# A change to a kernel

A Trainium2 kernel in raw Bass. Each change is traced through the code before it is run; then its result is given, and at the end why.

## The inputs

From the reference program:

~~~python
kernel_name = 'mk_sandwich_d1_jaxref_r4_44d4f3'
~~~

The reference program's inputs, by name, type and shape:

~~~text
L0_attn_hidden_states: float32 [2, 1024, 512]
L0_attn_Wq: float32 [512, 512]
L0_attn_bq: float32 [512]
L0_attn_Wk: float32 [512, 512]
L0_attn_bk: float32 [512]
L0_attn_Wv: float32 [512, 512]
L0_attn_bv: float32 [512]
L0_ffn_Wg: float32 [512, 8]
L0_ffn_W1: float32 [8, 512, 704]
L0_ffn_W3: float32 [8, 512, 704]
L0_ffn_W2: float32 [8, 704, 512]
L0_ffn_sw1: float32 [512, 704]
L0_ffn_sw3: float32 [512, 704]
L0_ffn_sw2: float32 [704, 512]
~~~

## The kernel

This version passes the check below. Parts that the changes do not touch are left out, as marked.

~~~python
from contextlib import ExitStack
import concourse.bass as bass
from concourse import mybir
ALU = mybir.AluOpType
ACT = mybir.ActivationFunctionType
AXX = mybir.AxisListType.X
F32 = mybir.dt.float32
F32R = mybir.dt.float32r
BF16 = mybir.dt.bfloat16
U32 = mybir.dt.uint32
P = 128
T = 2048
SEQ = 1024
D = 512
HEADS = 16
HD = 32
NB = 8
E = 8
H = 704
CAP = 256
TOP = 62
EPS = 1e-5
SCALE = HD ** -0.5
FAR = 4096.0
FAR_ROW = 1048576.0
VW = HD + 2
OB = 64
class Mark:
    def __init__(self, sem, count):
        self.sem, self.count = sem, count
class Slot:
    def __init__(self, sem):
        self.sem, self.count = sem, 0
    def next(self):
        self.count += 16
        return Mark(self.sem, self.count)
class Ring:
    def __init__(self, bufs, slots=None, first=()):
        self.bufs, self.n = bufs, -1
        self.busy = [list(first) for _ in bufs]
        self.slots = slots
    def take(self, at=None):
        if at is None:
            self.n += 1
        i = self.n % len(self.bufs) if at is None else at
        free, self.busy[i] = self.busy[i], []
        return i, self.bufs[i], free
class Queues:
    def __init__(self, sems):
        self.q = {e: [] for e in ("pe", "dve", "act", "pool", "sp")}
        self.sem = sems
        self.count = {e: 0 for e in sems}
    def do(self, e, fn, after=(), mark=True):
        inc = None
        out = None
        if mark:
            self.count[e] += 1
            inc = (self.sem[e], 1)
            out = Mark(self.sem[e], self.count[e])
        self.q[e].append((tuple(after), fn, inc))
        return out
    def dma(self, e, slot, fn, after=()):
        m = slot.next()
        self.q[e].append((tuple(after), fn, (slot.sem, 16)))
        return m
    def emit(self, e, eng):
        reached = {}
        for after, fn, inc in self.q[e]:
# ... lines 69 to 79 left out
def sandwich(nc, x, wq, bq, wk, bk, wv, bv, wg, w1, w3, w2, s1, s3, s2, out):
    xf = x.rearrange("b t d -> (b t) d")
    outf = out.rearrange("b t d -> (b t) d")
    qd = nc.dram_tensor("scr_q", (2, D, T), F32, kind="Internal").ap()
    kd = nc.dram_tensor("scr_k", (2, D, T), F32, kind="Internal").ap()
    vd = nc.dram_tensor("scr_v", (T, HEADS * VW), F32, kind="Internal").ap()
    qtok = nc.dram_tensor("scr_qtok", (T, D), F32, kind="Internal").ap()
    ctxd = nc.dram_tensor("scr_ctx", (T, D), F32, kind="Internal").ap()
    x1d = nc.dram_tensor("scr_x1", (T, D), F32, kind="Internal").ap()
    shd = nc.dram_tensor("scr_sh", (T, D), F32, kind="Internal").ap()
    xdd = nc.dram_tensor("scr_xd", (E * CAP, D), F32, kind="Internal").ap()
    h2d = nc.dram_tensor("scr_h2", (T // 2, D), F32, kind="Internal").ap()
    oed = nc.dram_tensor("scr_oe", (E * CAP, D), F32, kind="Internal").ap()
    qrows = qtok.rearrange("t (h d) -> (t h) d", d=HD)
    crows = ctxd.rearrange("t (h d) -> (t h) d", d=HD)
    with ExitStack() as top:
        sems = {e: top.enter_context(nc.semaphore(f"s_{e}")) for e in ("pe", "dve", "act", "pool")}
        Q = Queues(sems)
        do, dma = Q.do, Q.dma
        names = iter(range(1000))
        def slot():
            return Slot(top.enter_context(nc.semaphore(f"d{next(names)}")))
        def sb(stack, name, shape, dt=F32):
            return stack.enter_context(nc.sbuf_tensor(name, shape, dt))
        banks = [top.enter_context(nc.psum_tensor(f"bank{i}", [P, 512], F32)) for i in range(4)]
        wide = top.enter_context(nc.psum_tensor("wide", [P, 1024], F32))
        wide2 = top.enter_context(nc.psum_tensor("wide2", [P, 1024], F32))
        banks += [wide2[:, 0:512], wide2[:, 512:1024]]
        def f(ap):
            return ap.bitcast(F32)
        def copy(e, dst, src, after):
            if e == "act":
                return do(e, lambda g: g.activation(dst, src, ACT.Copy), after)
            return do(e, lambda g: g.tensor_copy(dst, src), after)
        def tt(dst, a, b, op, after, e="dve"):
            return do(e, lambda g: g.tensor_tensor(dst, a, b, op), after)
        def ts(dst, a, s1_, s2_, op0, op1, after, e="dve"):
            if op1 is None:
                return do(e, lambda g: g.tensor_scalar(dst, a, s1_, None, op0), after)
            return do(e, lambda g: g.tensor_scalar(dst, a, s1_, s2_, op0, op1), after)
        def act(dst, src, fn, after, **kw):
            return do("act", lambda g: g.activation(dst, src, fn, **kw), after)
        def red(dst, src, op, after):
            return do("dve", lambda g: g.tensor_reduce(dst, src, AXX, op), after)
        def mm(ps, a, b, start, stop, after=(), mark=False):
            return do("pe", lambda g: g.matmul(ps, a, b, start=start, stop=stop, skip_group_check=True),
                      after, mark=mark)
        def tr(ps, a, idn, after=(), mark=False):
            return do("pe", lambda g: g.transpose(ps, a, idn), after, mark=mark)
        def split(hi, lo, src, e_hi, after):
            a = copy(e_hi, hi, src, after)
            b = tt(lo, src, f(hi), ALU.subtract, list(after) + [a])
            return [a, b]
# ... lines 133 to 140 left out
        FG = sb(top, "FG", [P, 16], U32)
        GK = sb(top, "GK", [P, 16])
        GC = sb(top, "GC", [P, 16, HD])
        ISC = sb(top, "ISC", [P, 2, 8], U32)
        rb = sb(top, "R13", [P, 4, 2 * H])
        r2 = sb(top, "R2", [P, 6, D])
        CXB = [sb(top, f"CX{i}", [P, D]) for i in range(3)]
        XXB = [sb(top, f"XX{i}", [P, D]) for i in range(5)]
        STC = Ring([sb(top, f"STC{i}", [P, 16]) for i in range(4)])
# ... lines 150 to 154 left out
        IG = sb(early, "IG", [P, 2, 8], U32)
        G = sb(early, "G", [P, 16, HD])
# ... lines 157 to 159 left out
        WQK = [[sb(early, f"W{a}{h}", [P, 4, D], F32R) for h in "HL"] for a in "QK"]
        MX = Ring([sb(early, f"MX{i}", [P, 72]) for i in range(4)])
        MR = Ring([sb(early, f"MR{i}", [NB, P], F32R) for i in range(4)])
        W_ = Ring([wide, wide2])
# ... lines 164 to 183 left out
        NRM = [sb(early, f"NRM{b}", [16, SEQ]) for b in range(2)]
        TV = [sb(early, f"TV{b}", [16, 64]) for b in range(2)]
        TI = [sb(early, f"TI{b}", [16, 64], U32) for b in range(2)]
        IDF = [sb(early, f"IDF{b}", [16, 64]) for b in range(2)]
        FD = [sb(early, f"FD{b}", [16, 2, 64]) for b in range(2)]
        FS = [sb(early, f"FS{b}", [16, 2, 64]) for b in range(2)]
        EQ = [sb(early, f"EQ{b}", [16, 2, 64]) for b in range(2)]
        RC = sb(early, "RC", [16, 2])
# ... lines 192 to 209 left out
        def load_bias():
            dma("sp", cs, lambda g: g.dma_start(bqk[:, 0, :], bq.rearrange("(c p) -> p c", p=P),
                                                allow_slow_non_contiguous=True))
            dma("sp", cs, lambda g: g.dma_start(bqk[:, 1, :], bk.rearrange("(c p) -> p c", p=P),
                                                allow_slow_non_contiguous=True))
            dma("sp", cs, lambda g: g.dma_start(bvb[:, :], bv.partition_broadcast(P)))
            dma("sp", cs, lambda g: g.dma_start(wgs[:, :, :], wg.rearrange("(k p) e -> p k e", p=P)))
        def norm_scale(src, st, after):
            a = do("dve", lambda g: g.bn_stats(st[:, 8:14], src), after)
            a = do("dve", lambda g: g.bn_aggr(st[:, 0:2], st[:, 8:14]), [a])
            a = ts(st[:, 3:4], st[:, 1:2], EPS, None, ALU.add, None, [a])
            return do("pool", lambda g: g.tensor_tensor(st[:, 2:3], st[:, 3:4], mhalf[:, :], ALU.pow), [a, m_half])
        def product3(ps, lh, ll, rh, rl, start, stop, after=(), mark=False):
            mm(ps, lh, rh, start, False, after)
            mm(ps, lh, rl, False, False)
            return mm(ps, ll, rh, False, stop, mark=mark)
        stores = []
        fence = []
        jobs = [(s1, s3, s2)] + [(w1[e], w3[e], w2[e]) for e in range(E)] + [(s1, s3, s2)]
        s13, sr2 = [slot() for _ in range(3)], [slot() for _ in range(3)]
        busy13, busy2 = [[] for _ in range(3)], [[] for _ in range(3)]
        m13, m2 = {}, {}
        def load_13(j, g):
            v1, v3 = [a.rearrange("(k p) n -> p k n", p=P) for a in jobs[j][0:2]]
            after, busy13[g] = busy13[g], []
            c0, c1 = 256 * g, min(256 * g + 256, H)
            dma("sp", s13[g], lambda e: e.dma_start(rb[:, :, c0:c1], v1[:, :, c0:c1]), after)
            if g == 2:
                dma("sp", s13[g], lambda e: e.dma_start(rb[:, :, H:H + 64], v3[:, :, 640:H]), after)
            c3 = min(c1, 640)
            m13[j, g] = dma("sp", s13[g], lambda e: e.dma_start(rb[:, :, H + 64 + c0:H + 64 + c3], v3[:, :, c0:c3]),
                            after)
        def load_2(j, g):
            a2_ = jobs[j][2]
            after, busy2[g] = busy2[g], []
            if g < 2:
                m2[j, g] = dma("sp", sr2[g], lambda e: e.dma_start(
                    r2[:, 2 * g:2 * g + 2, :], a2_[256 * g:256 * g + 256, :].rearrange("(m p) n -> p m n", p=P)), after)
                return
            dma("sp", sr2[g], lambda e: e.dma_start(r2[:, 4, :], a2_[512:640, :]), after)
            for r in (slice(0, 64), slice(64, P)):
                m2[j, g] = dma("sp", sr2[g], lambda e, r=r: e.dma_start(r2[r, 5, :], a2_[640:H, :]), after)
        QS = Ring(QS0, [slot() for _ in QS0])
        KS = Ring(KS0, [slot() for _ in KS0])
        VS = Ring(VS0, [slot() for _ in VS0])
        m_ig = {}
        gs_slots = [slot() for _ in range(4)]
        gm, m_gt = [], {}
        def gather_q(b, after):
            for g in range(8):
                i = 8 * b + g
                gm.append(dma("pool", gs_slots[i % 4], lambda e, g=g, i=i: e.indirect_dma_start(
                    out=G[:, i, :], out_offset=None, in_=qrows[0:(b + 1) * SEQ * HEADS, :],
                    in_offset=bass.IndirectOffsetOnAxis(ap=IG[:, b, g:g + 1], axis=0)),
                    list(after) + [m_ig[b]] + ([gm[i - 4]] if i >= 4 else [])))
        heads, vq = {}, {}
        def load_head(n, after=()):
            b, h = divmod(n, HEADS)
            toks = slice(b * SEQ, (b + 1) * SEQ)
            rows = slice(h * HD, (h + 1) * HD)
            qi, qb, qfree = QS.take()
            ki, kb, kfree = KS.take()
            for part, l in enumerate((0, 1, 1)):
                mq = dma("sp", QS.slots[qi], lambda g, part=part, l=l: g.dma_start(
                    f(qb[32 * part:32 * part + 32, :]), qd[l, rows, toks]), qfree + list(after))
            for part, l in enumerate((0, 1, 0)):
                mk = dma("sp", KS.slots[ki], lambda g, part=part, l=l: g.dma_start(
                    f(kb[32 * part:32 * part + 32, :]), kd[l, rows, toks]), kfree + list(after))
            heads[n] = dict(qi=qi, q=qb, ki=ki, k=kb, mq=mq, mk=mk)
        def load_v(m, after=()):
            b, q4 = divmod(m, 4)
            vi, vb, vfree = VS.take()
            t0 = b * SEQ
            fr = vfree + list(after)
            cols = slice(q4 * 4 * VW, (q4 + 1) * 4 * VW)
            s = VS.slots[vi]
            dma("sp", s, lambda g: g.dma_start(vb[0:64, 0, :], vd[t0:t0 + 64, cols]), fr)
            dma("sp", s, lambda g: g.dma_start(
                vb[:, 1:8, :], vd[t0 + 64:t0 + 960, cols].rearrange("(j p) c -> p j c", p=P)), fr)
            mv = dma("sp", s, lambda g: g.dma_start(vb[64:128, 8, :], vd[t0 + 960:t0 + SEQ, cols]), fr)
            vq[m] = dict(i=vi, v=vb, m=mv)
        row_slots = [slot() for _ in range(6)]
        def row_max(n, u, at=None):
            hd = heads[n]
            wi, wb, wfree = W_.take(at)
            if u == 0:
                hd["mi"], hd["mx"], hd["mfree"] = MX.take()
                hd["mfree"].append(m_mxz)
            mx, mfree = hd["mx"], hd["mfree"]
            for a in range(4):
                i = 4 * u + a
                lo, hi = max(0, 128 * i - 64), min(SEQ, 128 * i + 192)
                c0 = a * 256 + (64 if i == 0 else 0)
                m_s = mm(wb[:, c0:c0 + hi - lo], hd["q"][0:96, i * P:(i + 1) * P], hd["k"][0:96, lo:hi],
                         True, True, [hd["mq"], hd["mk"]] + wfree, mark=(a == 3))
            if u == 0:
                a1 = red(mx[:, 0:1], wb[:, 64:256], ALU.max, [m_s] + mfree)
                a2 = red(mx[:, 1:4], wb[:, 256:1024].rearrange("p (a c) -> p a c", a=3), ALU.max, [m_s])
            else:
                a1 = red(mx[:, 4:7], wb[:, 0:768].rearrange("p (a c) -> p a c", a=3), ALU.max, [m_s])
                a2 = red(mx[:, 7:8], wb[:, 768:960], ALU.max, [m_s])
            W_.busy[wi].append(a2)
            hd["m_mx"] = a2
        def row_shift(n, ring, at=None):
            hd = heads[n]
            ti, tb, tfree = ring.take(at)
            m_t = tr(tb[0:72, 0:P], hd["mx"][:, :], ident[:, :], [hd["m_mx"], m_id] + tfree, mark=True)
            MX.busy[hd["mi"]].append(m_t)
            ri, rw, rfree = MR.take()
            m_c = copy("act", rw[:, :], tb[0:NB, 0:P], [m_t] + rfree)
            ring.busy[ti].append(m_c)
            qb = hd["q"]
            hd["m_row"] = dma("sp", row_slots[hd["qi"]], lambda g: g.dma_start(
                f(qb[96:97, :]).rearrange("o (b q) -> o b q", q=P), f(rw[:, :])), [m_c])
            MR.busy[ri].append(hd["m_row"])
        with ExitStack() as st:
            xr = Ring([r2[:, i, :] for i in range(4)], [slot() for _ in range(4)])
            zt = r2[:, 4, :]
            WHL = WQK + [[sb(st, f"WV{h}", [P, 4, D], F32R) for h in "HL"]]
# ... lines 329 to 331 left out
            HT = Ring([sb(st, f"HT{i}", [P, 2, 4, 512], F32R) for i in range(2)])
# ... lines 333 to 345 left out
            def load_x(t):
                i, b, free = xr.take()
                m = dma("sp", xr.slots[i], lambda g: g.dma_start(b[:, :], xf[t * P:(t + 1) * P, :]), free)
                xload.append((i, b, m))
            wload = []
            def load_w(w, parts):
                i, b, free = wraw.take()
                v = w.rearrange("(k p) n -> p k n", p=P)
                for c in range(0, D, D // parts):
                    m = dma("sp", wraw.slots[i], lambda g, c=c: g.dma_start(
                        b[:, :, c:c + D // parts], v[:, :, c:c + D // parts]), free)
                wload.append((i, b, m))
# ... lines 358 to 365 left out
            def split_w(n, c):
                i, b, m = wload[n]
                cc = slice(c * P, (c + 1) * P)
                s = split(WHL[n][0][:, :, cc], WHL[n][1][:, :, cc], b[:, :, cc], "act", [m])
                wraw.busy[i] += s
                m_w[n, c] = s
# ... lines 372 to 376 left out
            def ln_mean(t):
                i, xb, m = xload[t]
                si, sbuf, sfree = stt.take()
                ln[t] = dict(si=si, s=sbuf, m_r=norm_scale(xb[:, :], sbuf, [m] + sfree))
            def ln_norm(t):
                i, xb, m = xload[t]
                d = ln[t]
                sbuf = d["s"]
                d["hi"], hb, hfree = hn.take()
                m_h = ts(hb[:, :], xb[:, :], sbuf[:, 0:1], sbuf[:, 2:3], ALU.subtract, ALU.mult, [d["m_r"]] + hfree)
                d["h"], d["m_h"] = hb, m_h
                xr.busy[i].append(m_h)
                stt.busy[d["si"]].append(m_h)
                if t + 4 < 16:
                    load_x(t + 4)
# ... lines 392 to 407 left out
            def ln_work():
                n = tick_a[0]
                tick_a[0] += 1
                for back, fn in ((2, ln_turn), (1, ln_norm), (0, ln_mean)):
                    if 0 <= n - back < 16:
                        fn(n - back)
            def proj_group(g4):
# ... lines 415 to 419 left out
                def norms(c, i32, qb, m_q):
                    sqi, sq_, sqfree = sqr.take()
                    m_sq = act(sq_[:, :], qb[:, :], ACT.Square, [m_q] + sqfree)
                    def run():
                        m_n = mm(ps_n[0:16, :], sel[:, c, :], sq_[:, :], c == 0, c == 3,
                                 [m_sq, m_sel] + (m_nrm[-1:] if c == 0 else []), mark=True)
                        sqr.busy[sqi].append(m_n)
                        if c == 3:
                            m_nrm.append(copy("act", NRM[b][:, (g4 % 2) * 512:(g4 % 2 + 1) * 512],
                                              ps_n[0:16, :], [m_n]))
                    return run
# ... lines 431 to 447 left out
                for n in range(2):
                    for c in range(4):
                        pi, pb, pfree = pj.take()
                        cc = slice(c * P, (c + 1) * P)
                        for k in range(4):
                            m_p = product3(pb[:, :], WHL[n][0][:, k, cc], WHL[n][1][:, k, cc],
                                           HTb[:, 0, k, :], HTb[:, 1, k, :], k == 0, k == 3,
                                           pfree + ready + m_w[n, c], mark=(k == 3))
                        r32 = q32 if n == 0 else kv32
                        i32, qb, qfree = r32.take()
                        m_q = act(qb[:, :], pb[:, :], ACT.Identity, [m_p, m_bias] + qfree,
                                  bias=bqk[:, n, c:c + 1])
                        pj.busy[pi].append(m_q)
# ... lines 461 to 463 left out
                        dst = (qd if n == 0 else kd)[:, c * P:(c + 1) * P, tok:tok + 512]
                        m_s = dma("sp", hl.slots[li], lambda g, dst=dst, lb=lb: g.dma_start(
                            dst.rearrange("l p t -> p l t"), f(lb[:, :, :])), s)
                        hl.busy[li].append(m_s)
# ... lines 468 to 476 left out
                        if g4 == 0:
                            split_w(n + 1, c)
                            if n == 0 and c == 0:
                                load_w(wv, 1)
                        if n == 1 and c == 3 and g4 == 0:
                            m_wg.extend(split(wghl[:, :, 0, :], wghl[:, :, 1, :], wgs[:, :, :], "dve", [m_bias]))
                            stores.append(dma("sp", zs, lambda g: g.dma_start(
                                xdd.rearrange("(i p) d -> p i d", p=P),
                                zt[:, :].unsqueeze(1).broadcast_to([P, 16, D])), [k0]))
                        if c % 2 == 1:
                            ln_work()
                        topk_step(12 * g4 + 4 * n + c)
                        if g4 == 3 and n == 0 and c == 1:
                            load_head(0, kv_b0)
                            load_head(1, kv_b0)
                            load_v(0, kv_b0)
                for j in range(4):
                    pi, pb, pfree = pj.take()
                    for k in range(4):
                        m_p = product3(pb[:, :], HTb[:, 0, k, j * P:(j + 1) * P], HTb[:, 1, k, j * P:(j + 1) * P],
                                       WHL[2][0][:, k, :], WHL[2][1][:, k, :], k == 0, k == 3,
                                       pfree + ready + m_w[2, 3], mark=(k == 3))
                    while late:
                        late.pop(0)()
                    vi, vb, vfree = vtr.take()
                    m_v = tt(vb[:, :, 0:HD], pb[:, :].rearrange("p (h d) -> p h d", d=HD),
                             bvb[:, :].rearrange("p (h d) -> p h d", d=HD), ALU.add, [m_p, m_bias] + vfree)
                    pj.busy[pi].append(m_v)
                    topk_step(12 * g4 + 8 + j)
                    dst = vd[tok + j * P:tok + (j + 1) * P, :]
                    m_s = dma("sp", vtr.slots[vi], lambda g, dst=dst, vb=vb: g.dma_start(
                        dst, vb[:, :, :].rearrange("p h d -> p (h d)")), [m_v, m_vone])
                    vtr.busy[vi].append(m_s)
                    vstore.append(m_s)
                    if g4 == 3:
                        if j == 3:
                            fence_ps.extend([m_p, m_v, Q_last(Q, "act")])
                        first_maxima(j)
                HT.busy[hti].append(m_p)
            def first_maxima(j):
                if j == 0:
                    m_last = Q_last(Q, "pe")
                    W_.busy[:] = [qtp.busy[0] + m_nrm[-1:], tp.busy[0] + tp.busy[1]]
                    for r, w in ((QS, WQK[0][0]), (KS, WQK[1][0])):
                        for h in range(2):
                            r.bufs.append(w[0:97, 2 * h:2 * h + 2, :].rearrange("p k n -> p (k n)"))
                            r.busy.append([m_last])
                            r.slots.append(slot())
                    for i in (2, 3):
                        m_krow.append(do("pool", lambda g, b=KS.bufs[i]: g.memset(f(b[96:97, :]), -1.0),
                                         [m_last, Q_last(Q, "pool")]))
                    load_head(2, kv_b0)
                    load_head(3, kv_b0)
                if j == 2:
                    row_shift(0, W_, 0)
                row_max(j // 2, j % 2, 1 - j % 2)
            tk = [{} for _ in range(2)]
            def topk_round(b, r):
                N_, V_, I_ = NRM[b], TV[b], TI[b]
                prev = [tk[b]["m"]] if r else list(m_nrm[2 * b:2 * b + 2])
                v8 = V_[:, 8 * r:8 * r + 8]
                i8 = I_[:, 8 * r:8 * r + 8]
                a = do("dve", lambda g: g.max(v8, N_[:, :]), prev)
                b_ = do("dve", lambda g: g.max_index(i8, v8, N_[:, :]), [a])
                if r < 7:
                    b_ = do("dve", lambda g: g.match_replace(N_[:, :], v8, N_[:, :], -1.0), [a, b_])
                tk[b]["m"] = b_
            def topk_step(u):
                if u % 2 == 0 and 18 <= u < 34:
                    topk_round(0, (u - 18) // 2)
                if u == 35:
                    ti, tb, tfree = tp.take()
                    tp.busy[ti].append(topk_rows(0, tb, tfree))
                    gather_q(0, qt_b0)
                if u in (41, 43):
                    topk_round(1, (u - 41) // 2)
            def topk_rows(b, tb, tfree):
                F_, D_, S_f, E_ = IDF[b], FD[b], FS[b], EQ[b]
                a = copy("dve", F_[:, :], TI[b][:, :], [tk[b]["m"]])
                a = do("dve", lambda g: g.memset(F_[:, 62:63], 0.0), [a])
                a = do("dve", lambda g: g.memset(F_[:, 63:64], float(SEQ - 1)), [a])
                a1 = ts(E_[:, 0, :], F_[:, :], 0.0, FAR_ROW, ALU.is_equal, ALU.mult, [a])
                a2 = ts(E_[:, 1, :], F_[:, :], float(SEQ - 1), FAR_ROW, ALU.is_equal, ALU.mult, [a])
                a3 = do("dve", lambda g: g.memset(E_[:, :, 62:64], 0.0), [a1, a2])
                for r in range(2):
                    af = ts(D_[:, r, :], F_[:, :], float(HEADS), RC[:, b:b + 1], ALU.mult, ALU.add, [a, m_rc])
                s_ = tt(S_f[:, 0, :], D_[:, 0, :], E_[:, 0, :], ALU.add, [a3, af])
                s_ = tt(S_f[:, 0, :], S_f[:, 0, :], E_[:, 1, :], ALU.add, [s_])
                s_ = copy("dve", S_f[:, 1, :], S_f[:, 0, :], [s_])
                tr(tb[:, 0:16], D_[:, :, :].rearrange("p a b -> p (a b)"), ident[0:16, 0:16], [af] + tfree)
                m_t = tr(tb[:, 16:32], S_f[:, :, :].rearrange("p a b -> p (a b)"), ident[0:16, 0:16], [s_], mark=True)
                for o, dst in ((0, IG), (16, ISC)):
                    v = tb[:, o:o + 16].rearrange("p (g s) -> p g s", s=2)
                    for s in range(2):
                        m = copy("dve", dst[64 * s:64 * s + 64, b, :], v[64 * s:64 * s + 64, :, s], [m_t])
                m_ig[b] = m
                return m
            qt_b0, kv_b0, fence_ps = [], [], []
            for n in range(6):
                ln_work()
# ... lines 577 to 586 left out
        CX = Ring(CXB, [slot() for _ in CXB], first=fence)
        XX = Ring(XXB, [slot() for _ in XXB], first=fence)
# ... lines 589 to 592 left out
        def load_tile(t):
            ci, cb, cf = CX.take()
            xi, xb, xf_ = XX.take()
            mc = dma("sp", CX.slots[ci], lambda g: g.dma_start(cb[:, :], ctxd[t * P:(t + 1) * P, :]),
                     cf + ctx_ready[t // 8])
            mx_ = dma("sp", XX.slots[xi], lambda g: g.dma_start(xb[:, :], xf[t * P:(t + 1) * P, :]), xf_)
            loads[t] = (ci, cb, mc, xi, xb, mx_)
        hs = {}
        def h_mean(t):
            if t + 2 < 16 and t != 3:
                load_tile(t + 2)
            ci, cb, mc, xi, xb, mx_ = loads[t]
            si, sb_, sf = STC.take()
            hs[t] = dict(si=si, sb=sb_, m_r=norm_scale(cb[:, :], sb_, [mc] + sf))
        def h_x1(t):
            ci, cb, mc, xi, xb, mx_ = loads[t]
            d = hs[t]
            sb_ = d["sb"]
            m_n = ts(cb[:, :], cb[:, :], sb_[:, 0:1], sb_[:, 2:3], ALU.subtract, ALU.mult, [d["m_r"]])
            m_x1 = tt(xb[:, :], xb[:, :], cb[:, :], ALU.add, [m_n, mx_], e="pool")
            CX.busy[ci].append(m_x1)
            m_s = dma("sp", x1_slots[t % 4], lambda g: g.dma_start(x1d[t * P:(t + 1) * P, :], xb[:, :]),
                      [m_x1] + ([x1_marks[t - 4]] if t >= 4 else []))
            x1_marks.append(m_s)
            XX.busy[xi].append(m_s)
            d["m_x1"] = m_x1
        def h_mean2(t):
            d = hs[t]
            d["m_r"] = norm_scale(loads[t][4][:, :], d["sb"], [d["m_x1"]])
        with ExitStack() as st:
            def ring(name, n, shape, dt=F32, slots=False, first=fence_ps):
                return Ring([sb(st, f"{name}{i}", shape, dt) for i in range(n)],
                            [slot() for _ in range(n)] if slots else None, first=first)
            for r, shape, n, dt in ((QS, [97, SEQ], 6, F32R), (KS, [97, SEQ], 6, F32R), (VS, [P, 9, 4 * VW], 2, F32)):
                for i in range(len(r.bufs), n):
                    r.bufs.append(sb(st, f"late{next(names)}", shape, dt))
                    r.busy.append(list(fence))
                    r.slots.append(slot())
            PT = ring("PT", 6, [P, 512])
            PTG = ring("PTG", 3, [P, 512])
            RS = ring("RS", 2, [P, NB])
            OS = ring("OS", 2, [OB + VW, 512])
            PG = ring("PG", 1, [P, SEQ], first=fence)
            SG = ring("SG", 2, [P, 4], first=fence)
            GS = sb(st, "GS", [P, 8, 96], F32R)
            GT = sb(st, "GT", [96, 16, 192], F32R)
            CT = ring("CT", 2, [P, NB, P], slots=True, first=fence)
            ST_ = Ring(banks[0:3], first=fence_ps)
            O_ = Ring(banks[3:4], first=fence_ps)
            begun = fence
            m_krows = {i: m for i, m in enumerate(m_krow)}
            m_zgt = do("pool", lambda g: g.memset(f(GT[:, :, 64:128]), 0.0), fence + [Q_last(Q, "pool")])
            def late_rows():
                k0 = Q_last(Q, "pool")
                for i in range(len(m_krow), len(KS.bufs)):
                    k0 = do("pool", lambda g, b=KS.bufs[i]: g.memset(f(b[96:97, :]), -1.0), begun + [k0])
                    m_krows[i] = k0
                for b in VS.bufs[len(m_vzero):]:
                    do("pool", lambda g, b=b: g.memset(b[64:128, 0, :], 0.0), [k0])
                    k0 = do("pool", lambda g, b=b: g.memset(b[0:64, 8, :], 0.0), [k0])
                    m_vzero.append(k0)
            def stack_q(b):
                r = slice(8 * b, 8 * b + 8)
                a1 = copy("pool", GS[:, :, 32:64], G[:, r, :], gm[8 * b + 4:8 * b + 8] + begun + gs_busy)
                a2 = copy("pool", GS[:, :, 64:96], G[:, r, :], [a1])
                a3 = tt(GS[:, :, 0:32], G[:, r, :], f(GS[:, :, 32:64]), ALU.subtract, [a2], e="pool")
                wi, wb, wfree = W_.take()
                for k in range(8):
                    m_t = tr(wb[0:96, k * P:(k + 1) * P], f(GS[:, k, :]), ident[:, :],
                             [a2, a3] + wfree + begun, mark=(k == 7))
                gs_busy[:] = [m_t]
                m_gt[b] = copy("act", GT[:, r, :].rearrange("p r (z t) -> p r z t", z=3)[:, :, 0:3:2, :],
                               wb[0:96, :].rearrange("p (r z t) -> p r z t", r=8, z=2), [m_t] + begun)
                W_.busy[wi].append(m_gt[b])
            gs_busy = []
            ct, ctx_stored, gp = {}, {}, {}
            UNITS = (((1, 0, 0, 256), (5, 512, 256, 512)),
                     ((2, 128, 0, 256), (6, 640, 256, 512)),
                     ((3, 256, 0, 256), (7, 768, 256, 512)),
                     ((0, 0, 0, 128), (8, 896, 384, 512), (4, 384, 128, 384)))
            def local_scores(n, u):
                hd = heads[n]
                si, sbk, sfree = ST_.take()
                q, k = hd["q"], hd["k"]
                after = [hd["mq"], hd["mk"], hd["m_row"], m_krows[hd["ki"]]] + sfree
                for t, q0, c0, c1 in UNITS[u]:
                    k0 = min(max(0, 128 * t - 64), SEQ - P)
                    m_s = mm(sbk[:, c0:c1], k[0:97, k0:k0 + P], q[0:97, q0:q0 + c1 - c0], True, True, after,
                             mark=(t, q0, c0, c1) == UNITS[u][-1])
                if u == 3:
                    QS.busy[hd["qi"]].append(m_s)
                    KS.busy[hd["ki"]].append(m_s)
                pi, pt, pfree = PT.take()
                m_e = act(pt[:, :], sbk[:, :], ACT.Exp, [m_s] + pfree, scale=SCALE)
                ST_.busy[si].append(m_e)
                hd["pt", u] = (pi, pt, m_e)
            def local_values(n, u):
                hd = heads[n]
                V = vq[n // 4]
                v0 = (n % 4) * VW
                pi, pt, m_e = hd["pt", u]
                if u == 0:
                    hd["oi"], hd["o"], hd["ofree"] = O_.take()
                ob = hd["o"]
                after = [m_e, V["m"], m_vzero[V["i"]]] + hd["ofree"]
                parts = [(t, q0, c0, c1) for t, q0, c0, c1 in UNITS[u] if t != 4]
                if u == 3:
                    parts += [(4, 384, 128, 256), (4, 512, 256, 384)]
                for n_, (t, q0, c0, c1) in enumerate(parts):
                    row, col = OB * (q0 // 512), q0 % 512
                    m_o = mm(ob[row:row + HD + 1, col:col + c1 - c0], V["v"][:, t, v0:v0 + HD + 1], pt[:, c0:c1],
                             u == 0, u == 3, after, mark=(n_ == len(parts) - 1))
                PT.busy[pi].append(m_o)
                if u == 3:
                    si, os, sfree = OS.take()
                    m_c = copy("act", os[0:OB + HD + 1, :], ob[0:OB + HD + 1, :], [m_o] + sfree)
                    hd["out"] = (si, os, m_c)
            def local_turn(n):
                hd = heads[n]
                si, os, m_c = hd["out"]
                for a in range(4):
                    m_t = tr(hd["o"][:, a * P:a * P + OB + HD + 1], os[0:OB + HD + 1, a * P:(a + 1) * P],
                             ident[0:OB + HD + 1, 0:OB + HD + 1], [m_c, m_id], mark=(a == 3))
                OS.busy[si].append(m_t)
                hd["m_t"] = m_t
            def local_finish(n):
# ... lines 719 to 731 left out
                if j == 3:
                    b, q4 = divmod(m, 4)
                    mk = dma("sp", CT.slots[ci], lambda g: g.dma_start(
                        ctxd[b * SEQ:(b + 1) * SEQ, q4 * P:(q4 + 1) * P].rearrange("(a p) c -> p a c", p=P),
                        cb[:, :, :]), [m_f])
                    CT.busy[ci].append(mk)
                    ctx_stored[m] = [mk]
            def global_scores(i):
                wi, wb, wfree = W_.take()
                pgi, pg, pgfree = PG.take()
                sgi, sg, sgfree = SG.take()
                g_ = gp[i] = dict(pgi=pgi, pg=pg, sgi=sgi, sg=sg)
                for c in range(2):
                    for s in range(2):
                        hd = heads[2 * i + s]
                        m_s = mm(wb[:, c * 512:(c + 1) * 512], GT[:, i, 64 * s:64 * s + 128],
                                 hd["k"][0:96, c * 512:(c + 1) * 512], s == 0, s == 1,
                                 [hd["mk"], m_gt[i // 8], m_zgt] + wfree, mark=(c == 1))
                        if c == 1:
                            KS.busy[hd["ki"]].append(m_s)
                m_x = red(sg[:, 0:1], wb[:, :], ALU.max, [m_s] + sgfree)
                m_b = ts(sg[:, 1:2], sg[:, 0:1], -SCALE, None, ALU.mult, None, [m_x])
                g_["wi"], g_["w"], g_["m_b"], g_["pgfree"] = wi, wb, m_b, pgfree
            def global_exp(i):
                g_ = gp[i]
                g_["m_e"] = act(g_["pg"][:, :], g_["w"][:, :], ACT.Exp, [g_["m_b"]] + g_["pgfree"],
                                bias=g_["sg"][:, 1:2], scale=SCALE)
                W_.busy[g_["wi"]].append(g_["m_e"])
            TILES = ([0, 1, 2, 3], [4, 5, 6, 7], [8])
            def global_turn(i, r):
# ... lines 762 to 769 left out
                if r == 2:
                    PG.busy[g_["pgi"]].append(m_t)
                m_c = copy("act", pt[:, 0:n * P], tb[:, 0:n * P], [m_t] + pfree)
                ST_.busy[ti].append(m_c)
                g_["pt", r] = (pi, pt, m_c)
            def global_values(i, r):
                g_ = gp[i]
                V = vq[i // 2]
                v0 = (i % 2) * 2 * VW
                pi, pt, m_c = g_["pt", r]
                wfree = []
                if r == 0:
                    g_["wi"], g_["w"], wfree = W_.take()
                w = g_["w"]
                for k, t in enumerate(TILES[r]):
                    m_o = mm(w[0:2 * VW, 0:P], V["v"][:, t, v0:v0 + 2 * VW], pt[:, k * P:(k + 1) * P], t == 0, t == 8,
                             [m_c, V["m"], m_vzero[V["i"]]] + wfree, mark=(k == len(TILES[r]) - 1))
                PTG.busy[pi].append(m_o)
                if r < 2:
# ... lines 789 to 791 left out
                si, os, sfree = OS.take()
                m_c = copy("act", os[0:2 * VW, 0:P], w[0:2 * VW, 0:P], [m_o] + sfree)
                W_.busy[g_["wi"]].append(m_c)
                g_["os"] = (si, os, m_c)
            def global_back(i):
                g_ = gp[i]
                si, os, m_c = g_["os"]
                ti, tb, tfree = ST_.take()
                g_["back"] = (ti, tb)
                g_["m_t"] = tr(tb[:, 0:2 * VW], os[0:2 * VW, 0:P], ident[0:2 * VW, 0:2 * VW], [m_c, m_id] + tfree, mark=True)
                OS.busy[si].append(g_["m_t"])
# ... lines 803 to 817 left out
            def scatter_rows(m):
                for i in (2 * m, 2 * m + 1):
                    b, g = divmod(i, 8)
                    sc.append(dma("pool", sc_slots[i % 2], lambda e, b=b, g=g, i=i: e.indirect_dma_start(
                        out=crows, out_offset=bass.IndirectOffsetOnAxis(ap=ISC[:, b, g:g + 1], axis=0),
                        in_=GC[:, i, :], in_offset=None,
                        bounds_check=T * HEADS - 1, oob_is_err=False),
                        ctx_stored[m] + [gp[i]["m_f"], m_ig[b]] + ([sc[i - 2]] if i >= 2 else [])))
                if m % 4 == 3:
                    ctx_ready[m // 4] = sc[-2:]
            def rows_1():
                ti, tb, tfree = ST_.take()
                ST_.busy[ti].append(topk_rows(1, tb, tfree))
                gather_q(1, begun)
            chores = {1: late_rows, 25: rows_1, 47: lambda: stack_q(1)}
            for r in range(2, 8):
                chores[4 * r - 6] = lambda r=r: topk_round(1, r)
            for b in busy13 + busy2:
                b += begun
            ROW_MAX = {0: (0, 0), 2: (0, 1), 4: (1, 0), 5: (1, 1)}
            def slot_of(g):
                i, k = divmod(g, 8)
                late = 1 if i == 0 else 0
                if i < 16:
                    if k == 0 and i < 14:
                        load_head(2 * i + 4)
                        load_head(2 * i + 5)
                    if k == 2 and i % 2 == 0 and i < 14:
                        load_v(i // 2 + 1)
                    if k == 7 and 2 <= i < 8:
                        (load_13 if i < 5 else load_2)(0, (i - 2) % 3)
                    local_scores(g // 4, k % 4)
                    if k in ROW_MAX and i < 15:
                        row_max(2 * i + 2 + ROW_MAX[k][0], ROW_MAX[k][1])
                    if g == 1:
                        row_shift(1, ST_)
                        stack_q(0)
                    if k == 1 + late:
                        global_scores(i)
                if k == 4 and i < 15:
                    row_shift(2 * i + 2, ST_)
                if k == 7 and i < 15:
                    row_shift(2 * i + 3, ST_)
                if g >= 5 and g % 4 == 1:
                    local_turn((g - 5) // 4)
                if g >= 4 and g % 4 == 0:
                    for u in range(4):
                        local_values(g // 4 - 1, u)
                for p in (i - 1, i):
                    if 0 <= p < 16:
                        at = g - 8 * p - (1 if p == 0 else 0)
                        if 4 <= at < 7:
                            global_turn(p, at - 4)
                        if 5 <= at < 8:
                            global_values(p, at - 5)
                        if at == 8:
                            global_back(p)
                            global_finish(p)
                if k == 1 + late and i < 16:
                    global_exp(i)
                if g >= 5 and g % 4 == 1:
                    local_finish((g - 5) // 4)
                if k == 4 and i % 2 == 0 and 0 < i < 16:
                    scatter_rows(i // 2 - 1)
                if g == 76:
                    load_tile(0)
                    load_tile(1)
                if g >= 78 and g % 4 == 0 and (g - 80) // 4 < 12:
                    t, what = divmod((g - 80) // 4, 3)
                    (h_mean, h_x1, h_mean2)[what](t)
# ... lines 888 to 891 left out
            scatter_rows(7)
            fence = [gp[15]["m_f"], Q_last(Q, "pe"), Q_last(Q, "act"), Q_last(Q, "dve"), Q_last(Q, "pool")]
            fence_ct = ctx_stored[7]
        early.close()
        with ExitStack() as st:
            XT = Ring([sb(st, f"XT{i}", [P, 2, 4, 512], F32R) for i in range(2)])
            XL = Ring([sb(st, f"XL{i}", [P, 4, P]) for i in range(2)])
            H2 = sb(st, "H2", [P, 7, D])
            CUM = sb(st, "CUM", [P, 17, E])
# ... lines 901 to 904 left out
            HH = sb(st, "HH", [P, 2, 6, 512], F32R)
            h2s = [slot() for _ in range(2)]
            SIL = Ring([sb(st, f"SIL{i}", [P, 512]) for i in range(2)], first=fence_ct)
            OUTR = Ring([sb(st, f"OUTR{i}", [P, D]) for i in range(2)], [slot() for _ in range(2)],
                        first=fence_ct)
            LG = sb(st, "LG", [P, 10, 4, E])
            LS = sb(st, "LS", [P, 12, 4])
            XP = sb(st, "XP", [P, 16, E])
            XS = sb(st, "XS", [P, 2, 16])
            CUMB = sb(st, "CUMB", [P, 4, E], BF16)
            OHB = sb(st, "OHB", [P, 4, E], BF16)
            FSI = sb(st, "FSI", [P, 16], U32)
            UP = Ring(banks[0:4])
            DN = Ring([wide[:, 0:512], wide[:, 512:1024]])
            TPC = Ring([banks[4]])
            MSC = Ring([banks[5]])
# ... lines 921 to 925 left out
            def split_13(j, c, e_hi):
                s = slice(c * P, (c + 1) * P)
                g = (c if c < 6 else c - 6) // 2
                w13[c] = split(W13H[:, :, s], W13L[:, :, s], rb[:, :, s], e_hi, [m13[j, g]] + free13[c] + begun)
                busy13[g] += w13[c]
            def split_2(j, m, e_hi):
                w2m[m] = split(W2H[:, m, :], W2L[:, m, :], r2[:, m, :], e_hi, [m2[j, m // 2]] + free2[m] + begun + fence_ct)
                busy2[m // 2] += w2m[m]
# ... lines 934 to 986 left out
            def keep(dst_of, marks):
                def take(t, di, ps, m_p):
                    oi, ob, of = OUTR.take()
                    m_o = copy("act", ob[:, :], ps, [m_p] + of)
                    DN.busy[di].append(m_o)
                    dst = dst_of(t)
                    m_st = dma("sp", OUTR.slots[oi], lambda g: g.dma_start(dst, ob[:, :]), [m_o])
                    OUTR.busy[oi].append(m_st)
                    marks.append(m_st)
                return take
# ... lines 997 to 1000 left out
            def turned(src, dst, col, after, free, ring=None):
                ring = ring or TPC
                ti, tb, tf = ring.take()
                for k in range(4):
                    m_t = tr(tb[:, k * P:(k + 1) * P], src[:, k * P:(k + 1) * P], ident[:, :],
                             after + tf + begun, mark=(k == 3))
                s = split(dst[:, 0, :, col:col + P], dst[:, 1, :, col:col + P],
                          tb[:, :].rearrange("p (k t) -> p k t", k=4), "act", [m_t] + free)
                ring.busy[ti] += s
                return m_t, s
# ... lines 1011 to 1073 left out
            def route_count(g4):
# ... lines 1075 to 1081 left out
                L = LG[:, 1, :, :]
                def bc(v):
                    return v.unsqueeze(2).broadcast_to([P, 4, E])
# ... lines 1085 to 1174 left out
            def combine(t, other, after, release):
                gb, mg, ci, cb, mc, xi, xb, mx_ = comb[t]
                src = cb[:, :] if other is None else other
                a = do("dve", lambda g: g.scalar_tensor_tensor(
                    out=cb[:, :], in0=gb, scalar=GK[:, t:t + 1], in1=src, op0=ALU.mult, op1=ALU.add),
                    [mg] + mc + after)
                gfree[t % 4] = [a]
                release(a)
                si, sb_, sf = STC.take()
                comb[t] += (si, sb_, norm_scale(cb[:, :], sb_, [a] + sf))
            def conclude(t):
                gb, mg, ci, cb, mc, xi, xb, mx_, si, sb_, m_r = comb[t]
                m_n = ts(cb[:, :], cb[:, :], sb_[:, 0:1], sb_[:, 2:3], ALU.subtract, ALU.mult, [m_r])
                STC.busy[si].append(m_n)
                m_f = tt(xb[:, :], xb[:, :], cb[:, :], ALU.add, [m_n, mx_])
                CX.busy[ci].append(m_f)
                m_o = dma("sp", XX.slots[xi], lambda g: g.dma_start(outf[t * P:(t + 1) * P, :], xb[:, :]), [m_f])
                XX.busy[xi].append(m_o)
                finals.append(m_o)
            tick = [4]
            def work():
                n = tick[0]
                tick[0] += 1
                for back, fn in ((5, h_logits), (4, h_turn), (3, h_h2), (2, h_mean2), (1, h_x1), (0, h_mean)):
                    t = n - back
                    if 4 <= t < 16 or 0 <= t < 4 and fn is h_logits:
                        fn(t)
                        if fn is h_logits and t % 4 == 3:
                            route_count(t // 4)
                if n % 4 == 1 and 9 <= n <= 21:
                    route_place(n // 4 - 2)
# ... lines 1206 to 1221 left out
            for q, (job, g) in enumerate(passes):
                d_ = xt[q]
                N = 256 if 1 <= job <= 8 else 512
# ... lines 1225 to 1227 left out
                def next_13(m):
                    split_13(job + 1, m, "act")
                    if m < 5:
                        split_13(job + 1, 6 + m, "act")
# ... lines 1232 to 1268 left out
                if job == 0:
# ... lines 1270 to 1272 left out
                    k_ = keep(lambda t: shd[(4 * g + t) * P:(4 * g + t + 1) * P, :], m_sh)
                    def take(t, di, ps, m_p):
                        k_(t, di, ps, m_p)
                        if q == 0:
                            work()
# ... lines 1278 to 1283 left out
                else:
                    def take(t, di, ps, m_p):
                        combine(4 * g + t, ps, [m_p], lambda a: DN.busy[di].append(a))
                        if t % 2 == 1:
                            conclude(4 * g + t - 1)
                            conclude(4 * g + t)
                        if t < 2:
                            fetch(4 * g + t + 2, False)
# ... lines 1292 to 1297 left out
        def _(eng):
            Q.emit("sp", eng)
        @block.gpsimd
        def _(eng):
            Q.emit("pool", eng)
        @block.scalar
        def _(eng):
            Q.emit("act", eng)
        @block.vector
        def _(eng):
            Q.emit("dve", eng)
        @block.tensor
        def _(eng):
            Q.emit("pe", eng)
def Q_last(Q, e):
    return Mark(Q.sem[e], Q.count[e])
_INS = ['L0_attn_hidden_states', 'L0_attn_Wq', 'L0_attn_bq', 'L0_attn_Wk', 'L0_attn_bk', 'L0_attn_Wv', 'L0_attn_bv',
        'L0_ffn_Wg', 'L0_ffn_W1', 'L0_ffn_W3', 'L0_ffn_W2', 'L0_ffn_sw1', 'L0_ffn_sw3', 'L0_ffn_sw2']
_OUTS = [((2, 1024, 512), 'float32')]
def kernel(**inputs):
# ... lines 1318 to 1323 left out
    for name in _INS:
        a = _np.ascontiguousarray(inputs[name])
        arrays[f"in_{name}_dram"] = a
        args.append(nc.dram_tensor(f"in_{name}_dram", a.shape, _mybir.dt.from_np(a.dtype), kind="ExternalInput").ap())
    for i, (shape, dtype) in enumerate(_OUTS):
        dt = _mybir.dt.from_np(_np.dtype(dtype))
        args.append(nc.dram_tensor(f"out_{i}_dram", shape, dt, kind="ExternalOutput").ap())
# ... lines 1331 to 1335 left out
~~~

## The check

Each version is built for the chip and then run in the instruction-level simulator with its race detector on. The run must end, and the outputs must be finite and agree with the reference within bounds. A version can fail by a data race, a semaphore race, a deadlock, NaN or inf, wrong values, a read of memory that it has not written, or a refusal by the build. The simulator fills memory that was never written with NaN and refuses most reads of bytes that still belong to an earlier tile. The race detector takes semaphore waits and drains, with what follows from them, as order. Queue order serves between TensorE's matmuls and transposes, except in the row-tile case below; on another engine it does not order a compute instruction's write after an earlier compute instruction's read, whatever the distance. It also counts as data races, when nothing orders them, two engines on one PSUM bank and 32-partition quadrant, reads included; two matmuls from different row tiles of one tiling mode into one bank and quadrant; and two Pool instructions in which different Q7 cores both read or both write the same 16 partitions, the cores being counted from each operand's start partition. A wait on an engine's compute instruction covers its earlier compute instructions. Most reads of SBUF or PSUM bytes last written under another tensor's name are refused, padding included.

## Change 1, to the kernel above

~~~diff
--- before.py
+++ after.py
@@ -263,17 +263,17 @@
                     in_offset=bass.IndirectOffsetOnAxis(ap=IG[:, b, g:g + 1], axis=0)),
                     list(after) + [m_ig[b]] + ([gm[i - 4]] if i >= 4 else [])))
         heads, vq = {}, {}
-        def load_head(n, after=()):
+        def load_head(n, after=(), e="sp"):
             b, h = divmod(n, HEADS)
             toks = slice(b * SEQ, (b + 1) * SEQ)
             rows = slice(h * HD, (h + 1) * HD)
             qi, qb, qfree = QS.take()
             ki, kb, kfree = KS.take()
             for part, l in enumerate((0, 1, 1)):
-                mq = dma("sp", QS.slots[qi], lambda g, part=part, l=l: g.dma_start(
+                mq = dma(e, QS.slots[qi], lambda g, part=part, l=l: g.dma_start(
                     f(qb[32 * part:32 * part + 32, :]), qd[l, rows, toks]), qfree + list(after))
             for part, l in enumerate((0, 1, 0)):
-                mk = dma("sp", KS.slots[ki], lambda g, part=part, l=l: g.dma_start(
+                mk = dma(e, KS.slots[ki], lambda g, part=part, l=l: g.dma_start(
                     f(kb[32 * part:32 * part + 32, :]), kd[l, rows, toks]), kfree + list(after))
             heads[n] = dict(qi=qi, q=qb, ki=ki, k=kb, mq=mq, mk=mk)
         def load_v(m, after=()):
@@ -490,6 +490,7 @@
                             load_head(0, kv_b0)
                             load_head(1, kv_b0)
                             load_v(0, kv_b0)
+                m_keys = m_p
                 for j in range(4):
                     pi, pb, pfree = pj.take()
                     for k in range(4):
@@ -511,22 +512,21 @@
                     if g4 == 3:
                         if j == 3:
                             fence_ps.extend([m_p, m_v, Q_last(Q, "act")])
-                        first_maxima(j)
+                        first_maxima(j, m_keys)
                 HT.busy[hti].append(m_p)
-            def first_maxima(j):
+            def first_maxima(j, m_keys):
                 if j == 0:
-                    m_last = Q_last(Q, "pe")
                     W_.busy[:] = [qtp.busy[0] + m_nrm[-1:], tp.busy[0] + tp.busy[1]]
                     for r, w in ((QS, WQK[0][0]), (KS, WQK[1][0])):
                         for h in range(2):
                             r.bufs.append(w[0:97, 2 * h:2 * h + 2, :].rearrange("p k n -> p (k n)"))
-                            r.busy.append([m_last])
+                            r.busy.append([m_keys])
                             r.slots.append(slot())
                     for i in (2, 3):
                         m_krow.append(do("pool", lambda g, b=KS.bufs[i]: g.memset(f(b[96:97, :]), -1.0),
-                                         [m_last, Q_last(Q, "pool")]))
-                    load_head(2, kv_b0)
-                    load_head(3, kv_b0)
+                                         [m_keys, Q_last(Q, "pool")]))
+                    load_head(2, kv_b0, "act")
+                    load_head(3, kv_b0, "act")
                 if j == 2:
                     row_shift(0, W_, 0)
                 row_max(j // 2, j % 2, 1 - j % 2)
@@ -641,7 +641,6 @@
             O_ = Ring(banks[3:4], first=fence_ps)
             begun = fence
             m_krows = {i: m for i, m in enumerate(m_krow)}
-            m_zgt = do("pool", lambda g: g.memset(f(GT[:, :, 64:128]), 0.0), fence + [Q_last(Q, "pool")])
             def late_rows():
                 k0 = Q_last(Q, "pool")
                 for i in range(len(m_krow), len(KS.bufs)):
@@ -653,9 +652,11 @@
                     m_vzero.append(k0)
             def stack_q(b):
                 r = slice(8 * b, 8 * b + 8)
-                a1 = copy("pool", GS[:, :, 32:64], G[:, r, :], gm[8 * b + 4:8 * b + 8] + begun + gs_busy)
+                a1 = copy("pool", GS[:, :, 32:64], G[:, r, :], gm[8 * b + 4:8 * b + 8] + fence_ps + gs_busy + [Q_last(Q, "pool")])
                 a2 = copy("pool", GS[:, :, 64:96], G[:, r, :], [a1])
                 a3 = tt(GS[:, :, 0:32], G[:, r, :], f(GS[:, :, 32:64]), ALU.subtract, [a2], e="pool")
+                if b == 0:
+                    m_zgt.append(do("pool", lambda g: g.memset(f(GT[:, :, 64:128]), 0.0), begun + [a3]))
                 wi, wb, wfree = W_.take()
                 for k in range(8):
                     m_t = tr(wb[0:96, k * P:(k + 1) * P], f(GS[:, k, :]), ident[:, :],
@@ -664,7 +665,7 @@
                 m_gt[b] = copy("act", GT[:, r, :].rearrange("p r (z t) -> p r z t", z=3)[:, :, 0:3:2, :],
                                wb[0:96, :].rearrange("p (r z t) -> p r z t", r=8, z=2), [m_t] + begun)
                 W_.busy[wi].append(m_gt[b])
-            gs_busy = []
+            gs_busy, m_zgt = [], []
             ct, ctx_stored, gp = {}, {}, {}
             UNITS = (((1, 0, 0, 256), (5, 512, 256, 512)),
                      ((2, 128, 0, 256), (6, 640, 256, 512)),
@@ -746,7 +747,7 @@
                         hd = heads[2 * i + s]
                         m_s = mm(wb[:, c * 512:(c + 1) * 512], GT[:, i, 64 * s:64 * s + 128],
                                  hd["k"][0:96, c * 512:(c + 1) * 512], s == 0, s == 1,
-                                 [hd["mk"], m_gt[i // 8], m_zgt] + wfree, mark=(c == 1))
+                                 [hd["mk"], m_gt[i // 8]] + m_zgt + wfree, mark=(c == 1))
                         if c == 1:
                             KS.busy[hd["ki"]].append(m_s)
                 m_x = red(sg[:, 0:1], wb[:, :], ALU.max, [m_s] + sgfree)
@@ -847,7 +848,7 @@
                     if k == 7 and 2 <= i < 8:
                         (load_13 if i < 5 else load_2)(0, (i - 2) % 3)
                     local_scores(g // 4, k % 4)
-                    if k in ROW_MAX and i < 15:
+                    if k in ROW_MAX and k != 4 and i < 15:
                         row_max(2 * i + 2 + ROW_MAX[k][0], ROW_MAX[k][1])
                     if g == 1:
                         row_shift(1, ST_)
@@ -863,6 +864,8 @@
                 if g >= 4 and g % 4 == 0:
                     for u in range(4):
                         local_values(g // 4 - 1, u)
+                if k == 4 and i < 15:
+                    row_max(2 * i + 2 + ROW_MAX[k][0], ROW_MAX[k][1])
                 for p in (i - 1, i):
                     if 0 <= p < 16:
                         at = g - 8 * p - (1 if p == 0 else 0)
~~~

### Trace

1. Hunks in order.
 - `load_head` gains `e`; its six DMAs keep their `QS.slots` and `KS.slots` semaphores.
 - `m_keys = m_p` is taken after the Q/K projection loops.
 - `first_maxima` uses `m_keys` for `m_last` over `WQK[0][0]`, `WQK[1][0]` and the row-96 memsets. Heads 2 and 3 load from the act queue.
 - The memset of `GT[:, :, 64:128]` leaves the stage start and enters `stack_q(0)`; `m_zgt` becomes a list.
 - `a1`, the first write of `GS`, waits on `fence_ps` and the last Pool mark in place of `begun`.
 - `global_scores` adds the list.
 - `row_max` at k == 4 moves behind `row_shift`, `local_turn` and `local_values`.

2. Does `m_keys` cover every read of the weight buffers? In group 3 the loop `for n in range(2)`, `for c in range(4)` ends at n=1, c=3. There `m_p` is the mark of the last matmul of `product3(..., k == 3)`. The matmuls reading `WHL[0]` and `WHL[1]` are all at or before it in the PE queue. The V products behind it read `WHL[2]`, `HTb` only. The `late` closures visible from `norms` read `sel` and `sq_`. A wait on this mark covers the earlier TensorE instructions, so the reads are closed. Lines in between are partly left out; the printed ones do not rebind `m_p` before the assignment.

3. Are the split writes of those weights ordered before the DMA? Each product waits `m_w[n, c]`, which is the pair `[a, b]` from `split`, for c = 0..3. `m_keys` follows all of these, so act and dve writes precede the new writes. The bytes keep the tensor names of `WQK`, so naming is unchanged.

4. Is the semaphore count right on the act queue? Slots 2 and 3 are new. Head 2 raises its Q slot by 3 x 16 = 48 and its K slot by 48, all from act, and readers wait for 48. The Trainium skill, in "DMA: Bandwidth & Descriptors", says two in-flight DMAs can fill a shared count early unless the full sum is awaited; only the full 48 is used. The next load into slot 2, from sp, waits `qfree`/`kfree`, whose `m_s` waited both `mq` and `mk`. No increment mixes with an unfinished wait.

5. Can the act DMA lose an order that sp supplied silently? Its waits are explicit: `qfree + list(after)`, that is `m_keys` and `kv_b0`. The filling of `kv_b0` is left out, but the same list guards sp's `load_head(0, kv_b0)`. Whether it names every store cannot be printed here; nothing visible attaches meaning to the queue. A plain F32-to-F32 DMA from act is HWDGE and casts nothing, so it is legal.

6. Can act block for ever? It waits for `m_keys`, a PE instruction that depends only on earlier act work such as `m_q` and `split`, and for batch-0 stores already queued on sp. There is no backward edge. `Q_last(Q, "act")` counts only `do`, so it is undisturbed.

7. Row 96 of the new Q buffers: `row_shift(2, ...)` writes it after `m_c`, after `m_t`, after `m_mx`, after a matmul that waited `hd["mq"]`, which waited `m_keys`. Row 96 of K is memset after `m_keys` and the last Pool mark; `local_scores` waits `m_krows`. The load writes partitions 0 to 95 only. Closed.

8. `GT` memset. Who reads columns 64:128 first? `global_scores(0)` runs at k == 1 + late = 2; `stack_q(0)` runs at g == 1. The list therefore holds one mark when it is expanded. The memset waits `begun + [a3]`, so the old bytes are free. The act copy writes z = 0 and 2, columns 0:64 and 128:192, disjoint from the memset. `stack_q(1)` needs no second memset because all 16 rows were cleared at b = 0. The list is bound before any call. Closed.

9. Neighbours on Pool. `a1` waits the last Pool mark, `a2` waits `a1`, `a3` waits `a2`, memset waits `a3`. `late_rows`, a chore for slot 1, begins with `k0 = Q_last(Q, "pool")` and waits on it. If the chore ran before `stack_q`, `a1` would wait on its last memset instead. Either way different-core sharing is ordered.

10. Is `fence_ps` enough for `GS`? It holds the last V matmul, `m_v` and the last act mark; with the Pool mark all four compute engines are covered up to there. What it lacks is the store DMAs, which read buffers such as `hl` and `vtr`. Which old bytes lie under `GS`? Late buffers: 2 x 4096 for Q if four exist, the same for K, giving 16384. A VS buffer is 9 x 136 x 4 = 4896. Taking one late VS: 21280. PT 12288 gives 33568, PTG 6144 gives 39712, RS 64 gives 39776, OS 4096 gives 43872, PG 4096 gives 47968, SG 32 gives about 48000, and GS 3072 ends at about 51072.

11. The old stack from the same base: `WV` 2 x 8192 = 16384, an unseen part (lines 329 to 331), then `HT` 2 x 16384 = 32768, ending at 49152 plus the unseen part. `GS` stays within it if the unseen part holds at least about 1950 bytes, less than one [P, 512] tile. Three lines of declarations before `HT` could hold that, but this is unseen. With two early VS buffers `GS` would end at about 46176, inside `HT` regardless. `HT` is read by PE and by the dve subtract of `split`, and written by the turn splits on act and dve, which `fence_ps` covers. The store buffers `hl` and `vtr` are not in the printed prefix. The suspicion leans closed without being fully closed.

12. `G` is read by `a1`: it waits `gm[4:8]`, and each `gm[i]` waited `gm[i - 4]`, so all eight gathers are in. For b = 1, `gm[12:16]` does likewise and `gs_busy` holds the PE reads of `GS`. The transposes still wait `begun`, so PSUM is guarded as before.

13. The moved `row_max`, at g = 4: it now comes after `row_shift(2, ST_)` and `local_values(0, 0..3)`. `row_shift(2)` needs head 2's `m_mx`, set by k = 0 and k = 2, not by the moved call, which is `row_max(3, 0)`. `row_max(3, 1)` is at k = 5 and `row_shift(3)` at k = 7, both later. At i = 7 it is head 17, at i = 14 head 31; the guard `i < 15` is retained.

14. Do ring orders change? `local_values` takes `O_` and `OS`, `row_shift` takes ST_ and MR, `local_turn` takes none. `W_` is next taken in `global_values` inside the p loop, still behind the moved call. MX order stays by head. Thus banks and busy lists are the same.

15. Could the new PE order make a cycle? The matmuls of `local_values` wait act's `m_e`, V's load, the Pool mark in `m_vzero` and `ofree`, which is `fence_ps` for head 0 and comes from earlier `local_finish` work after it. None waits on the moved maxima. The moved maxima wait `wfree` from earlier consumers. The reads of Q and K by `row_max` still precede that head's `local_scores`, whose mark frees the buffers.

16. Weighing: values are unchanged and no cycle or count fault appears. The riskiest new access is `a1` writing `GS` behind `fence_ps`. It is closed by `m_p`, `m_v` and the act and Pool marks if its bytes lie over `WV`, the unseen small rings and `HT`; if they touched a store buffer, a data race would be first. The forecast is that the version passes.

Verdict before the run: it passes the check (chance of passing: 80 in 100).

### Result

The version passed the check. It also gave the right result on a Trainium2 chip.

## Why change 1 passed

A near version failed with a data race:

~~~text
RaceCondition: Serialization hazard (Pool instruction with Q7 core 0 writing SBUF partitions 96-111 then Pool instruction with Q7 core 6 writing SBUF partitions 96-111): the earlier instruction is Pool instruction #69 and engine Pool is only synchronized with Pool instructions through #68 when the current instruction issues; two Q7 cores both reading, or both writing, the same 16 SBUF partitions at the same time can corrupt data and hang the Pool engine (seen on trn2 hardware). Make the Pool engine wait for the earlier instruction's completion before it issues the current one.
Earlier instruction:
[cut]
~~~

From that version to this one:

~~~diff
--- before.py
+++ after.py
@@ -653,5 +653,5 @@
             def stack_q(b):
                 r = slice(8 * b, 8 * b + 8)
-                a1 = copy("pool", GS[:, :, 32:64], G[:, r, :], gm[8 * b + 4:8 * b + 8] + fence_ps + gs_busy)
+                a1 = copy("pool", GS[:, :, 32:64], G[:, r, :], gm[8 * b + 4:8 * b + 8] + fence_ps + gs_busy + [Q_last(Q, "pool")])
                 a2 = copy("pool", GS[:, :, 64:96], G[:, r, :], [a1])
                 a3 = tt(GS[:, :, 0:32], G[:, r, :], f(GS[:, :, 32:64]), ALU.subtract, [a2], e="pool")
~~~

The riskiest place is the first `GS` write, `a1` in `stack_q(0)`. Before the change, the `GT` memset with `fence + [Q_last(Q, "pool")]` stood ahead of `stack_q` on Pool, so Pool had waited for its earlier memsets. The change moves that memset behind `a3` and swaps `begun` for `fence_ps`, whose printed marks are `m_p`, `m_v` and an act mark, none from Pool. The added `[Q_last(Q, "pool")]` restores the wait.

The near version differs by that term alone. Its message has core 0 writing partitions 96-111 in Pool #69, then core 6 writing them. Cores count from the operand's start partition, so core 0 there fits `memset(f(b[96:97, :]), -1.0)`, and core 6 fits the full-height copy from partition 0. The pair is likely the second memset of `for i in (2, 3)`, which waits for the first (synchronized through #68), and `a1`; the message as printed names neither. The deciding rule is the message's and the check's: Pool must wait for completion before another core writes the same 16 partitions. The GPSIMD page agrees that consecutive Pool instructions are no barrier between cores.

The trace in hindsight. The forecast was right. Step 9 decided it: `a1` waits the last Pool mark, so "different-core sharing is ordered". It did not name the start-96 memset, and step 16 ranked the bytes under `GS` above it.

Step 6 is false: `m_keys` "depends only on earlier act work". Its product also waits `m_w[n, c]`, which holds the dve subtract of `split`, behind a load; no backward edge follows.

Step 14 is false where it says `W_` is next taken in `global_values`: after the moved call at k == 4, the next take is the `row_max` at k == 5, which stands before `global_values` in that slot. The order of `W_` takes is still unchanged, since nothing that `row_max` was moved past takes `W_` at k == 4.

Step 11's "inside `HT` regardless" is a guess: about 43104 to about 46176 lies there only if the unseen part is at most about 26720 bytes. Steps 2, 5, 9, 10 and 11 rest partly on left-out lines. The pass settles, for the check, the doubts over `kv_b0` and `GS`; the chip run gave the right result.

To carry over. When a Pool instruction is moved or its wait list narrowed, check which earlier Pool writes its waits also covered, counting Q7 cores from each operand's start partition, as with a one-row memset at 96 before a full-height copy.
